# A change to a kernel

A Trainium2 kernel in raw Bass. Each change is traced through the code before it is run; then its result is given, and at the end why.

## The inputs

The reference program's inputs, by name, type and shape:

~~~text
x: float32 [2, 512, 128]
ctx_1024: float32 [2, 77, 128]
mask_BxS2_ik0: int32 [2, 77]
L0_xattn_Wq: float32 [128, 128]
L0_xattn_Wk: float32 [128, 128]
L0_xattn_Wv: float32 [128, 128]
L0_xattn_Wo: float32 [128, 128]
L0_ffn_ln1_w: float32 [128]
L0_ffn_ln1_b: float32 [128]
L0_ffn_q_w: float32 [128, 128]
L0_ffn_q_b: float32 [128]
L0_ffn_k_w: float32 [128, 128]
L0_ffn_k_b: float32 [128]
L0_ffn_v_w: float32 [128, 128]
L0_ffn_v_b: float32 [128]
L0_ffn_o_w: float32 [128, 128]
L0_ffn_o_b: float32 [128]
L0_ffn_ln2_w: float32 [128]
L0_ffn_ln2_b: float32 [128]
L0_ffn_router_w: float32 [128, 16]
L0_ffn_fc1_w: float32 [16, 128, 512]
L0_ffn_fc1_b: float32 [16, 512]
L0_ffn_fc2_w: float32 [16, 512, 128]
L0_ffn_fc2_b: float32 [16, 128]
L1_xattn_Wq: float32 [128, 512]
L1_xattn_Wk: float32 [128, 512]
L1_xattn_Wv: float32 [128, 512]
L1_xattn_Wo: float32 [512, 128]
L1_xattn_bo: float32 [128]
L1_ffn_Wqkv: float32 [384, 128]
L1_ffn_bqkv: float32 [384]
L1_ffn_Wo: float32 [128, 128]
L1_ffn_bo: float32 [128]
L1_ffn_g1: float32 [128]
L1_ffn_be1: float32 [128]
L1_ffn_g2: float32 [128]
L1_ffn_be2: float32 [128]
L1_ffn_Wg: float32 [8, 128]
L1_ffn_W1: float32 [8, 128, 512]
L1_ffn_b1: float32 [8, 512]
L1_ffn_W2: float32 [8, 512, 128]
L1_ffn_b2: float32 [8, 128]
L2_xattn_Wq: float32 [1024, 128]
L2_xattn_Wk: float32 [1024, 128]
L2_xattn_Wv: float32 [1024, 128]
L2_xattn_Wu: float32 [128, 1024]
L2_xattn_bu: float32 [128]
L2_xattn_qn_w: float32 [64]
L2_xattn_qn_b: float32 [64]
L2_xattn_kn_w: float32 [64]
L2_xattn_kn_b: float32 [64]
L2_ffn_norm1_w: float32 [128]
L2_ffn_norm2_w: float32 [128]
L2_ffn_wq: float32 [128, 128]
L2_ffn_wk: float32 [128, 128]
L2_ffn_wv: float32 [128, 128]
L2_ffn_wo: float32 [128, 128]
L2_ffn_router_w: float32 [128, 8]
L2_ffn_sh_gate: float32 [128, 256]
L2_ffn_sh_up: float32 [128, 256]
L2_ffn_sh_down: float32 [256, 128]
L2_ffn_e_gate: float32 [8, 128, 256]
L2_ffn_e_up: float32 [8, 128, 256]
L2_ffn_e_down: float32 [8, 256, 128]
L3_xattn_Wq: float32 [1024, 128]
L3_xattn_Wk: float32 [1024, 128]
L3_xattn_Wv: float32 [1024, 128]
L3_xattn_Wo: float32 [128, 1024]
L3_xattn_bo: float32 [128]
L3_ffn_gate_v: float32 [8, 128]
L3_ffn_gate_g: float32 [8]
L3_ffn_gate_b: float32 [8]
L3_ffn_w1_v: float32 [8, 512, 128]
L3_ffn_w1_g: float32 [8, 512]
L3_ffn_b1: float32 [8, 512]
L3_ffn_w2_v: float32 [8, 128, 512]
L3_ffn_w2_g: float32 [8, 128]
L3_ffn_b2: float32 [8, 128]
~~~

## The kernel

This version passes the check below. Parts that the changes do not touch are left out, as marked.

~~~python
from contextlib import ExitStack
import numpy as np
import concourse.bass as bass
from concourse import mybir
ALU = mybir.AluOpType
ACT = mybir.ActivationFunctionType
F32 = mybir.dt.float32
BF16 = mybir.dt.bfloat16
I32 = mybir.dt.int32
AX_X = mybir.AxisListType.X
P = 128
B = 2
S = 512
TB = S // P
NT = B * TB
KV = 77
BANK = 512
# ... lines 18 to 25 left out
    dict(G=1, H=16, dh=8, mask=True, qk_norm=False, bias=False),
    dict(G=4, H=8, dh=64, mask=False, qk_norm=False, bias=True),
    dict(G=8, H=16, dh=64, mask=False, qk_norm=True, bias=True),
    dict(G=8, H=16, dh=64, mask=False, qk_norm=False, bias=True),
]
MOE = [
    dict(E=16, C=4, act=ACT.Gelu, W=1028),
    dict(E=8, C=4, act=ACT.Relu, W=1028),
    dict(E=8, C=2, act=ACT.Silu, W=768),
    dict(E=8, C=4, act=ACT.Silu, W=1028),
]
CAPACITY = 2 * -(-B * S // 16)
E0 = 16
SLOTS = E0 * CAPACITY
TILES1 = B * S // P + 8 - 1
ROWS_OUT = B * S + TILES1 * P
# ... lines 42 to 124 left out
def expert_layout(inp):
    up = lambda w: w
    down = lambda w: w.reshape(w.shape[0], -1, P, P).transpose(0, 2, 1, 3).reshape(w.shape[0], P, -1)
    bias = lambda v: v.reshape(v.shape[0], 4, P).transpose(0, 2, 1)
# ... lines 129 to 143 left out
def program(nc, x, mask, packed, experts, rows, zeros, out, answers, sorted_out, tokens_in, parts_q, parts_k, at):
    ctx = ExitStack()
    with ctx:
        def sb(name, shape, dt=F32):
# ... lines 148 to 162 left out
        wexp = sb("wexp", [P, 2, 1028])
# ... lines 164 to 168 left out
        small = sb("small", [P, 4, 64])
        arena = sb("arena", [P, ARENA])
# ... lines 171 to 173 left out
        tile_e = sb("tile_e", [P, 24], I32)
# ... lines 175 to 181 left out
        def bank(n, lo, hi, rows=P):
            return psum[0:rows, n * BANK + lo:n * BANK + hi]
        def take(sizes):
            views, a = {}, 0
            for name, n in sizes.items():
                views[name] = arena[:, a:a + n]
                a += n
            assert a <= ARENA, a
            return views
        def two(v):
            return v.rearrange("p (j n) -> p j n", j=2)
        X = take(dict(qT=8192, E=4 * CHUNKED, PT=3 * CHUNKED, sq=2048, xn=NT * P))
        X2 = take(dict(qT=8192, qn=4096, qsq=4096, kn=2048, gap=768, E=4 * CHUNKED, PT=3 * CHUNKED))
# ... lines 195 to 206 left out
        U = take(dict(P=16 * S, q=8 * S, k=8 * S, v0=TB * HS * 32, top=32, mp=48, rest=16, xn=S, lg=NT * 16, gap=32,
# ... lines 208 to 217 left out
        spare = wexp[:, :, :].rearrange("p s n -> p (s n)")
# ... lines 219 to 222 left out
        H = take(dict(qkv=NT * 384, prod=4 * S, sc=128, cc=NT * P))
        M = take(dict(h=2 * 2048, s=2048, w2n=1024, s2=8 * P, diag=8 * P, gv=P, gwT=8, ga=P, gb=P, gc=P,
                      m12=256, pre=256, tot=16, mk=256, gT=NT * P, gates=NT * 16))
        logits, xn_moe = U["lg"], values_out_all[:, 1280:1280 + NT * P]
# ... lines 227 to 229 left out
        s1_all, s2_col = n_sum[:, 0:32], n_sum[:, 32:40]
        hT, sg, w2n = two(M["h"]), two(M["s"]), two(M["w2n"])
        D = take(dict(past_M=12032, w=2 * 1028, xin=4 * P, xe=2 * P, h=2 * 512, y=4 * P, back=16 * P, loc=256, slot=64))
        ranks, row_sums = D["xin"][:, 0:P], D["xin"][:, 2 * P:2 * P + 64]
# ... lines 234 to 239 stand in the diff
        in_held = [sem(f"in_held{n}") for n in range(5)]
        dve_step, pool_step = sems("dve_step pool_step")
        x_stat, x_rstd, x_xn, x_xTp, x_xT = sems("x_stat x_rstd x_xn x_xTp x_xT")
        kn_ps, kn_ok, kT_ps, k_ps, v_ps, k_own, v_own = sems("kn_ps kn_ok kT_ps k_ps v_ps k_own v_own")
# ... lines 244 to 259 left out
        m_stat, m_rstd, m_xn, m_xTp, m_xT, lg_ps, lg_ok = sems("m_stat m_rstd m_xn m_xTp m_xT lg_ps lg_ok")
# ... lines 261 to 266 left out
        w0_in = [sem(f"w0_in{n}") for n in range(4)]
        d_stored = [sem(f"d_stored{n}") for n in range(4)]
        d_back = [sem(f"d_back{n}") for n in range(4)]
        slots_ok, d_hot = sems("slots_ok d_hot")
        d_T, d_xe, d_H, d_h, d_O, d_y, d_done = sems("d_T d_xe d_H d_h d_O d_y d_done")
        f_stat, f_rstd, f_done = sems("f_stat f_rstd f_done")
        cleared, tiles_ok, sent = sems("cleared tiles_ok sent")
        q_in = [sem(f"q_in{n}") for n in range(4)]
        t1_e, t1_p, t1_av = sems("t1_e t1_p t1_av")
        block = ctx.enter_context(nc.Block())
        def tile(i, j):
            return bass.ds(i * P + j * S, P)
# ... lines 279 to 286 left out
            def then(self, instruction):
                self.n += 1
                instruction.then_inc(self.sem, 1)
                at = self.base + self.n
                self.eng.wait_ge(self.sem, at if self.i is None else self.i * self.per + at)
        AFTER0, HELD0, STORED0, BACK0 = E0, 2 + E0, 16 * (1 + E0 // 4), 16 * 4
# ... lines 293 to 472 left out
        def _(sp):
            sp.dma_start(x_res[:, :].rearrange("p (t d) -> p t d", d=P),
                         x.rearrange("(t p) d -> p t d", p=P)).then_inc(in_x, 16)
            first = 0
            for n, end in enumerate(ends):
                sp.dma_start(held[:, first:end], packed[:, first:end]).then_inc(in_held[n], 16)
                first = end
                if n == 0:
                    sp.dma_start(mask_i[:, :, :], mask).then_inc(in_mask, 16)
            def load(l, e, side):
                W = MOE[l]["W"]
                src = experts[l].rearrange("e p n -> p e n")[:, bass.ds(e, 1), :]
                sp.dma_start(wexp[:, side:side + 1, 0:W], src).then_inc(w_in[side], 16)
            def load0(e, side):
                src = experts[0].rearrange("e p n -> p e n")[:, bass.ds(e, 1), :]
                sp.dma_start(W0[side].unsqueeze(1), src).then_inc(w0_in[side], 16)
            def store_answer(e, side):
                sp.wait_ge(d_y, e + 3)
                dst = answers.rearrange("(e p) d -> p e d", p=P)[:, bass.ds(e, 1), :]
                sp.dma_start(dst, D["y"][:, side * P:(side + 1) * P].unsqueeze(1)).then_inc(d_stored[side], 16)
            def load_ahead(e, side):
                sp.wait_ge(d_O, e + 1)
                load0(e + 4, side)
            def store_split(u, b):
                q_rows = parts_q[u, b].rearrange("(p n) t -> p n t", n=3)
                first = 2 * (B * u + b) + 1
                for n, (k_ready, k_at, q_ready, q_at) in enumerate(((hi_ok, first, hi_ok, first + 1),
                                                                    (k_split, first, q_split, first),
                                                                    (k_split, first + 1, q_split, first + 1))):
                    sp.wait_ge(k_ready, k_at)
                    sp.dma_start(parts_k[u, b, n].rearrange("(p n) t -> p n t", n=3),
                                 k_parts[:, n, :].unsqueeze(1).broadcast_to([P, 3, S])).then_inc(part_out[b], 16)
                    sp.wait_ge(q_ready, q_at)
                    sp.dma_start(q_rows[:, n, :], q_parts[:, n, :]).then_inc(part_out[b], 16)
            def load_group(u, x):
                b, g = divmod(x, 4)
                if x >= 4:
                    sp.wait_ge(ut_ps, t_count(u, "keys", 8 * (x - 4) + 7, 1))
                for n in range(3):
                    rows = slice(24 * n, 24 * n + 24)
                    sp.dma_start(k_ring[rows, x % 4, :, :],
                                 parts_k[u, b, n].rearrange("(h e) t -> e h t", e=24)[:, 4 * g:4 * g + 4, :])\
                      .then_inc(rep_in[x % 4], 16)
                    sp.dma_start(q_ring[rows, x % 4, :, :],
                                 parts_q[u, b].rearrange("(h e) t -> e h t", e=24)[:, 4 * g:4 * g + 4, :])\
                      .then_inc(rep_in[x % 4], 16)
            def load_top(u, x):
                sp.wait_ge(ut_ok, t_count(u, "top", x))
                for j in range(4):
                    sp.dma_start(q_ring[ROWS:ROWS + 3, x % 4, j, :], top_row[3 * j:3 * j + 3, x % 2, :]).then_inc(top_in[x % 2], 16)
            def selfattn(u):
                store_split(u, 0)
                sp.wait_ge(ones_set, u + 1)
                split_stored(sp, u, 0)
                for x in range(4):
                    load_group(u, x)
                for x in range(GROUPS):
                    load_top(u, x)
                    if x == 1:
                        store_split(u, 1)
                        split_stored(sp, u, 1)
# ... lines 534 to 542 left out
            sp.wait_ge(uo_ps, 4 * 2 * GROUPS)
            for side in range(2, 4):
                load0(side, side)
            for e in range(8):
                sp.dma_start(rows3[:, e, :], rows[e]).then_inc(n_in, 16)
            sp.dma_start(tokens_in[B * S:ROWS_OUT, :], zeros).then_inc(cleared, 16)
            with sp.Fori(0, E0 // 4 - 1) as i:
                for k in range(4):
                    load_ahead(i * 4 + k, k)
                    store_answer(i * 4 + k, k)
# ... lines 553 to 575 stand in the diff
                n = MOE[l]["E"] + (l == 2)
                sp.wait_ge(ye_ps, 2 + KB[l])
                if l == 2:
                    selfattn(1)
# ... lines 580 to 582 left out
                with sp.Fori(0, (n - 2) // 2) as i:
                    for side in range(2):
                        sp.wait_ge(ye_ps, i * 4 + (2 + KB[l] + 2 * side + 2))
                        load(l, i * 2 + (side + 2), side)
                if n % 2:
                    sp.wait_ge(ye_ps, 2 + KB[l] + 2 * (n - 2))
                    load(l, n - 1, 0)
            block_done(sp, 8)
            sp.dma_start(out.rearrange("(t p) d -> p t d", p=P),
                         x_res[:, :].rearrange("p (t d) -> p t d", d=P)).then_inc(stored, 16)
            sp.wait_ge(stored, 16)
        @block.gpsimd
        def _(pool):
# ... lines 596 to 599 left out
            def rsqrt(dst, src, ready, at, done):
                pool.wait_ge(ready, at)
                n = src.shape[-1]
                pool.tensor_tensor(dst, src, half[0:src.shape[0], 0:n], ALU.pow).then_inc(done, 1)
# ... lines 604 to 634 left out
            def inverse_norms():
                pool.wait_ge(n_max, 1)
                for v in (s1_all[:, 0:16], s1_all[:, 16:32], s2_col):
                    pool.tensor_tensor(v, v, half[:, 0:v.shape[-1]], ALU.pow).then_inc(n_inv, 1)
            def xattn(l):
                L = XATTN[l]
                all_tokens(x_stat, l + 1, x_rstd)
                if L["bias"]:
# ... lines 643 to 652 left out
                for n in range(HALVES[l]):
# ... lines 654 to 664 left out
                    inv = small[:, n % 4, 16:24].unsqueeze(2).broadcast_to([P, 8, KV])
# ... lines 666 to 690 left out
            def queues():
                pool.wait_ge(slots_ok, 1)
                for side in range(4):
                    pool.wait_ge(d_stored[side], 16 * (1 + E0 // 4))
                for g, n in returns():
                    pool.indirect_dma_start(
                        D["back"][:, n * P:(n + 1) * P], None, answers,
                        bass.IndirectOffsetOnAxis(ap=slot_i[:, n:n + 1], axis=0))\
# ... lines 699 to 721 stand in the diff
                gv = small[0:8, 0, 33:34]
                step.then(pool.tensor_tensor(gv, gv, half[0:8, 0:1], ALU.pow))
                pool.tensor_tensor(gv, gv, w("m3_gate_g"), ALU.mult).then_inc(n_pow, 1)
            def row_norms3():
# ... lines 726 to 729 left out
            def experts3():
                pool.wait_ge(n_s2, 2)
                with pool.Fori(0, 4) as i:
                    for side in range(2):
                        pool.wait_ge(w_in[side], i * 16 + 16 * (WB[3][side] + 1))
                        carry(5 + side)
                        pool.tensor_copy(s1_now[:, side, :], s1_all[:, bass.ds(i * 8 + side * 4, 4)])
                        pool.tensor_tensor(w2n[:, side, :].rearrange("p (c d) -> p c d", d=P),
                                           wexp[:, side, 512:1024].rearrange("p (c d) -> p c d", d=P),
                                           M["s2"][:, bass.ds(i * 256 + side * P, P)].unsqueeze(1).broadcast_to([P, 4, P]),
                                           ALU.mult).then_inc(w2n_ok, 1)
            for l in range(4):
# ... lines 742 to 744 left out
                elif l != 3:
# ... lines 746 to 750 left out
                elif l == 1:
# ... lines 752 to 756 left out
                elif l == 3:
# ... lines 758 to 761 left out
        def _(act):
# ... lines 763 to 946 left out
            def gating(l):
                E_ = MOE[l]["E"]
# ... lines 949 to 961 left out
            def turned_gates(l):
                E_ = MOE[l]["E"]
                act.wait_ge(gT_ps, [1, 2, 0, 3][l])
                act.activation(gatesT[0:E_, :], psum[0:E_, GB[l] * BANK:(GB[l] + 2) * BANK], ACT.Copy).then_inc(gT_ok, 1)
            def experts(l):
                m = MOE[l]
                n, func = m["E"], m["act"]
                def hidden(e, side, b):
# ... lines 970 to 975 left out
                    for c in range(4):
# ... lines 977 to 979 left out
                        kw = dict(bias=wexp[:, side, 1024 + c:1025 + c])
# ... lines 981 to 999 left out
                if l == 2:
                    for b in range(B):
                        hidden(n, 0, b)
# ... lines 1003 to 1017 stand in the diff
                block_done(act, 7)
                act.activation(M["gv"][0:8, :], w("m3_gate_v"), ACT.Square, accum_out=small[0:8, 0, 32:33]).then_inc(n_gv, 1)
                act.wait_ge(n_gvT, 1)
# ... lines 1021 to 1025 left out
            def experts0():
                def activate(e, side, i):
                    act.wait_ge(d_H, e + 1)
                    act.wait_ge(w0_in[side], i * 16 + 16)
                    for c in range(4):
                        last = act.activation(D["h"][:, side % 2 * BANK + c * P:side % 2 * BANK + (c + 1) * P],
                                              bank(2 + side % 2, c * P, (c + 1) * P), ACT.Gelu,
                                              bias=W0[side][:, 1024 + c:1025 + c])
                    last.then_inc(d_h, 1)
                act.preload_act_table(ACT.Gelu)
                def gates_turned(e, side, i):
                    if isinstance(e, int) and e == E0 - 3:
# ... lines 1038 to 1043 left out
            for l in range(4):
# ... lines 1045 to 1047 left out
                elif l == 3:
# ... lines 1049 to 1056 left out
                elif l == 1:
                    experts1()
                else:
                    experts(l)
        @block.vector
        def _(dve):
# ... lines 1063 to 1065 left out
            dve.sem_inc(d_xe, 2)
            dve.sem_inc(x_done, 2)
            dve.sem_inc(d_y, 2)
# ... lines 1069 to 1075 left out
            def carry(j):
                dve.memset(small[:, j, 63:64], 0.0)
# ... lines 1078 to 1113 left out
            def centre_weights():
                held_in(dve, 3)
                for v in (by_head(w("x2_wq")), by_head(w("x2_wk"))):
                    step.then(dve.tensor_reduce(small[:, 1, 0:16], v, AX_X, ALU.add))
                    step.then(dve.tensor_scalar(small[:, 1, 16:32], small[:, 1, 0:16], 1.0 / 64, None, ALU.mult))
                    step.then(dve.tensor_tensor(v, v, small[:, 1, 16:32].unsqueeze(2).broadcast_to([P, 16, 64]),
                                                ALU.subtract))
                dve.memset(small[:, 1, 63:64], 0.0).then_inc(centred, 1)
# ... lines 1122 to 1173 left out
            def xattn(l):
# ... lines 1175 to 1198 left out
                if L["qk_norm"]:
# ... lines 1200 to 1202 left out
                    dve.wait_ge(x_xTp, 2 * l + 2)
# ... lines 1204 to 1292 left out
            def selfattn(u):
# ... lines 1294 to 1302 left out
                def normalise(x):
# ... lines 1304 to 1306 left out
                    inv = small[:, 2 + x % 2, 0:16].rearrange("p (t j) -> p t j", t=TB).unsqueeze(3)
# ... lines 1308 to 1311 left out
                def projected(b):
                    r_, x_ = (v[:, b * S:(b + 1) * S] for v in (r_res, x_res))
                    dve.wait_ge(us_ps, s_count(u, "project", b))
                    dve.tensor_tensor(r_, r_, bank(s_bank("project", b), 0, BANK), ALU.add).then_inc(us_ok, 1)
                    dve.wait_ge(us_ok, s_count(u, "project", b))
                    if u == 0:
                        step.then(dve.tensor_tensor(tiles(r_), tiles(r_), wide(w("s0_o_b")), ALU.add))
                    dve.tensor_tensor(x_, x_, r_, ALU.add)
# ... lines 1320 to 1323 left out
                def routed(b):
                    E_ = MOE[l]["E"]
                    dve.wait_ge(us_ps, s_count(u, "router", b))
                    dve.tensor_copy(logits[:, b * TB * E_:(b + 1) * TB * E_], bank(s_bank("router", b), 0, TB * E_))\
# ... lines 1328 to 1353 left out
            def experts_input(l, src):
# ... lines 1355 to 1363 left out
                E_ = MOE[l]["E"]
                dve.wait_ge(lg_ps, l // 2 + 1)
                src = bank(XT[l] + 2, 0, NT * E_)
                if l == 3:
                    dve.tensor_tensor(logits[:, 0:NT * E_].rearrange("p (t e) -> p t e", e=E_),
                                      src.rearrange("p (t e) -> p t e", e=E_),
                                      w("m3_gate_b").unsqueeze(1).broadcast_to([P, NT, E_]), ALU.add).then_inc(lg_ok, 1)
                else:
                    dve.tensor_copy(logits[:, 0:NT * E_], src).then_inc(lg_ok, 1)
            def moe_input(l):
                held_in(dve, 4)
                moments(x_res, m_stat)
                norms3()
                experts_input(l, x_res)
            def two_token():
                held_in(dve, 2)
                sc = H["sc"]
                heads = lambda v: v.rearrange("p (n d) -> p n d", d=32)
                qkv = H["qkv"].rearrange("p (b t n) -> p b t n", b=B, t=TB)
                prod = H["prod"].rearrange("p (q k n) -> p q k n", q=B, k=B)
# ... lines 1384 to 1389 stand in the diff
                    last = dve.tensor_tensor(qkv[:, b], raw, w("h_bqkv").unsqueeze(1).broadcast_to([P, TB, 384]), ALU.add)
                step.then(last)
                for j in range(B):
                    for k in range(B):
# ... lines 1394 to 1412 left out
                for b in range(B):
                    r_ = r_res[:, b * S:(b + 1) * S]
                    dve.wait_ge(t_y, b + 1)
                    step.then(dve.tensor_tensor(r_, r_, bank(2 + b, 0, BANK), ALU.add))
                    step.then(dve.tensor_tensor(tiles(r_), tiles(r_), wide(w("h_bo")), ALU.add))
                moments(r_res, m_stat)
                experts_input(1, r_res)
            def norms3():
                dve.wait_ge(n_gv, 1)
                dve.tensor_scalar(small[0:8, 0, 33:34], small[0:8, 0, 32:33], 1e-24, None, ALU.max).then_inc(n_max, 1)
                dve.wait_ge(n_pow, 1)
                dve.tensor_scalar(M["gv"][0:8, :], w("m3_gate_v"), small[0:8, 0, 33:34], None, ALU.mult).then_inc(n_pow, 1)
            def norm_rows3():
                dve.wait_ge(n_ok, 1)
                for n in range(2):
                    for e in range(4 * n, 4 * n + 4):
                        last = dve.tensor_scalar(M["diag"][:, e * P:(e + 1) * P], w("ident"), s2_col[:, e:e + 1], None, ALU.mult)
                    last.then_inc(n_diag, 1)
            def top_mask(dst, src, n, shape):
                bc = lambda v: v.unsqueeze(2).broadcast_to(shape)
                best = small[:, 0, 0:NT] if n == 0 else small[:, 0, 8:16]
                first = small[:, 0, 16:24]
                step.then(dve.tensor_reduce(best, src, AX_X, ALU.max))
                step.then(dve.tensor_tensor(dst, src, bc(best), ALU.is_equal))
                step.then(dve.tensor_tensor(dst, dst, w("firstness", 0, shape[2]).unsqueeze(1).broadcast_to(shape), ALU.mult))
                step.then(dve.tensor_reduce(first, dst, AX_X, ALU.max))
                step.then(dve.tensor_tensor(dst, dst, bc(first), ALU.is_equal))
            def gating(l):
                E_ = MOE[l]["E"]
                shape = [P, NT, E_]
                n = NT * E_
                bc = lambda v: v.unsqueeze(2).broadcast_to(shape)
                t3 = lambda v: v[:, 0:n].rearrange("p (t e) -> p t e", e=E_)
                LG, ga, gb, gc = t3(logits), t3(M["ga"]), t3(M["gb"]), t3(M["gc"])
                G_ = gates[:, :, 0:E_]
                total = small[:, 0, 24:32]
                if l == 3:
                    dve.wait_ge(lg_ok, 2)
                    top_mask(ga, LG, 0, shape)
                    step.then(dve.scalar_tensor_tensor(M["gc"][:, 0:n], M["ga"][:, 0:n], FMIN, logits[:, 0:n], ALU.mult, ALU.add))
                    top_mask(gb, gc, 1, shape)
                    dve.tensor_tensor(G_, ga, gb, ALU.add).then_inc(gate_ok, 1)
                else:
                    m1, m2 = (M["m12"][:, k * n:k * n + n] for k in range(2))
                    top_mask(t3(m1), LG, 0, shape)
                    step.then(dve.scalar_tensor_tensor(M["gc"][:, 0:n], m1, FMIN, logits[:, 0:n], ALU.mult, ALU.add))
                    top_mask(t3(m2), gc, 1, shape)
                    dve.tensor_tensor(gc, LG, bc(small[:, 0, 0:NT]), ALU.subtract).then_inc(g_sub, 1)
# ... lines 1461 to 1464 left out
                if l == 0:
# ... lines 1466 to 1473 left out
                    step.then(dve.tensor_tensor(D["loc"], bank(0, 0, 2 * n), M["mk"], ALU.mult))
                    step.then(dve.tensor_tensor(ranks, D["loc"][:, 0:n], D["loc"][:, n:2 * n], ALU.add))
                    return
                if l == 2:
                    step.then(dve.tensor_reduce(small[:, 0, 0:NT], gc, AX_X, ALU.max))
                    dve.tensor_tensor(gc, gc, bc(small[:, 0, 0:NT]), ALU.subtract).then_inc(g_sub, 1)
# ... lines 1480 to 1486 left out
                if l != 2:
                    add_biases(l)
            def places_in_tiles(n):
                at, first = Z["at"][:, 0:n], Z["first"][:, 0:n]
                slot = small[:, 0, 48:48 + n]
# ... lines 1492 to 1505 left out
            def places1():
                n, E_ = NT * 8, 8
                shape = [P, NT, E_]
                t3 = lambda v: v[:, 0:n].rearrange("p (t e) -> p t e", e=E_)
                e8 = lambda v: v.rearrange("p (e k) -> p e k", k=8)
                square = [P, 8, 8]
                m, pre, ga = t3(M["m12"]), t3(M["pre"]), t3(M["ga"])
                tiles_of, start = small[:, 0, 32:40], small[:, 0, 40:48]
                ended = small[:, 1, 32:40]
                dve.wait_ge(lg_ok, 1)
                top_mask(m, t3(logits), 0, shape)
                step.then(dve.memset(pre[:, 0, :], 0.0))
                for t in range(1, NT):
                    step.then(dve.tensor_tensor(pre[:, t, :], pre[:, t - 1, :], m[:, t - 1, :], ALU.add))
                dve.tensor_tensor(M["tot"][:, 0:E_], pre[:, NT - 1, :], m[:, NT - 1, :], ALU.add).then_inc(g_m, 1)
                dve.tensor_copy(gates[:, :, 0:E_], m).then_inc(gate_ok, 1)
                dve.wait_ge(g_loc, 2)
# ... lines 1523 to 1528 left out
                step.then(dve.tensor_tensor(ga, t3(bank(0, 0, n)), start.unsqueeze(1).broadcast_to(shape), ALU.add))
                step.then(dve.tensor_tensor(ga, ga, m, ALU.mult))
                step.then(dve.tensor_reduce(small[:, 0, 48:56], ga, AX_X, ALU.add))
# ... lines 1532 to 1538 left out
                dve.tensor_tensor(row_i[:, 0:24], row, off, ALU.add).then_inc(slots_ok, 1)
                step.then(dve.tensor_tensor(e8(M["mk"][:, 128:192]), e8(w("r_within")), each, ALU.mult))
                step.then(dve.tensor_reduce(ended, e8(M["mk"][:, 128:192]), AX_X, ALU.add))
                past = M["h"][:, 2048:2240].rearrange("p (j e) -> p j e", e=8)
# ... lines 1543 to 1574 stand in the diff
                dve.wait_ge(gate_ok, [1, 2, 0, 3][l])
                dve.tensor_tensor(acc[:, :], acc[:, :], psum[:, BB[l] * BANK:(BB[l] + 2) * BANK], ALU.add).then_inc(b2_ok, 1)
                dve.wait_ge(b2_ok, [1, 2, 0, 3][l])
            def gates0():
                E_ = E0
                n = NT * E_
                shape = [P, NT, E_]
                bc = lambda v: v.unsqueeze(2).broadcast_to(shape)
                ga = M["ga"][:, 0:n].rearrange("p (t e) -> p t e", e=E_)
                G_ = gates[:, :, 0:E_]
                total = small[:, 0, 24:32]
                q3 = lambda v: v.rearrange("p (n e) -> p n e", e=E_)
                place = D["slot"][:, 0:16]
                step.then(dve.tensor_tensor(q3(M["pre"]), q3(M["mk"]),
                                            w("queue").unsqueeze(1).broadcast_to([P, 2 * NT, E_]), ALU.mult))
                step.then(dve.tensor_tensor(M["pre"], M["pre"], D["loc"], ALU.add))
                step.then(dve.tensor_reduce(place, q3(M["pre"]), AX_X, ALU.add))
                dve.tensor_copy(slot_i[:, 0:16], place).then_inc(slots_ok, 1)
# ... lines 1593 to 1603 left out
                step.then(dve.tensor_reduce(D["slot"][:, 48:64], q3(M["mk"]), AX_X, ALU.add))
            def experts(l):
# ... lines 1606 to 1617 left out
                def gather(e, side, b):
                    dve.wait_ge(ye_ps, e * 2 + (2 + KB[l] + b + 1))
                    dve.wait_ge(acc_ok, e * 2 + (2 + KB[l] + b - 1))
                    for t in range(TB):
                        a = acc[:, b * S + t * P:b * S + t * P + P]
                        last = dve.scalar_tensor_tensor(a, bank(4 + b, t * P, t * P + P),
                                                        gflat[:, bass.ds(e + (b * TB + t) * 16, 1)], a, ALU.mult, ALU.add)
# ... lines 1625 to 1630 left out
            def experts0():
                def features(e, side, i):
                    dve.wait_ge(d_T, e + 1)
                    dve.tensor_scalar(D["xe"][:, side % 2 * P:(side % 2 + 1) * P], bank(side % 2, 0, P),
                                      w("s0_ln2_w"), w("s0_ln2_b"), ALU.mult, ALU.add).then_inc(d_xe, 1)
                def answer(e, side, i):
                    dve.wait_ge(d_O, e + 1)
                    dve.wait_ge(d_stored[side], i * 16 + 16)
                    dve.tensor_copy(D["y"][:, side * P:(side + 1) * P], bank(4 + side % 2, 0, P)).then_inc(d_y, 1)
                def selected(e, side, i):
                    if not isinstance(e, int) or e > 1:
                        dve.wait_ge(d_T, e - 1)
                    dve.tensor_tensor(chosen[side % 2].rearrange("p (t c) -> p t c", c=P),
                                      w("places").unsqueeze(1).broadcast_to([P, NT, P]),
                                      ranks.rearrange("p (t e) -> p t e", e=E0)[:, :, bass.ds(e, 1)].broadcast_to([P, NT, P]),
# ... lines 1646 to 1650 left out
                add_biases(0)
# ... lines 1652 to 1660 left out
                for g in range(2 * B):
                    dve.wait_ge(d_back[g], 16 * 4)
                    for n in [n for group, n in returns() if group == g]:
                        a = x_res[:, n % NT * P:(n % NT + 1) * P]
                        last = dve.scalar_tensor_tensor(a, D["back"][:, n * P:(n + 1) * P], D["slot"][:, 48 + n:49 + n], a,
                                                        ALU.mult, ALU.add)
# ... lines 1667 to 1699 left out
        def _(pe):
            pe.sem_inc(ye_ps, 2)
            ident = w("ident")
            mm, turn = pe.matmul, pe.transpose
            def prep(l):
# ... lines 1705 to 1709 left out
                if l == 1:
                    pe.wait_ge(d_h, 2 + E0)
                    pe.wait_ge(d_y, 2 + E0)
                elif l == 2:
                    pe.wait_ge(d_y, HELD0 + TILES1)
# ... lines 1715 to 1759 left out
                for b, half in parts:
# ... lines 1761 to 1765 left out
                    mm(psum[:, first + HALF:first + CHUNKED], wo[:, 0:P], w("nought"), start=True, stop=True).then_inc(w_ps, 1)
# ... lines 1767 to 1775 left out
            def xattn(l):
# ... lines 1777 to 1788 left out
                for b in range(B):
# ... lines 1790 to 1792 left out
                    last.then_inc(x_xTp, 1)
# ... lines 1794 to 1896 left out
            def selfattn(u):
# ... lines 1898 to 1981 left out
                def router(b):
                    E_ = MOE[l]["E"]
# ... lines 1984 to 2031 left out
            def project(first, src, weights):
                for t in range(NT):
                    last = mm(bank(first + t // TB, t % TB * P, (t % TB + 1) * P), src[:, t * P:(t + 1) * P], weights,
# ... lines 2035 to 2037 left out
            def experts_input(l, src):
# ... lines 2039 to 2041 left out
                E_ = MOE[l]["E"]
                router_w = M["gwT"] if l == 3 else w(f"m{l}_router")
                for t in range(NT):
                    pe.wait_ge(m_xT, (l - 1) + t // TB + 1)
                    last = mm(bank(XT[l] + 2, t * E_, (t + 1) * E_), xT_all[:, t * P:(t + 1) * P], router_w,
# ... lines 2047 to 2051 left out
            def two_token():
# ... lines 2053 to 2057 left out
                for t in range(NT):
                    mm(bank(t, 0, 384), xT_all[:, t * P:(t + 1) * P], w("h_wqkv"), start=True, stop=True).then_inc(qkv_ps, 1)
# ... lines 2060 to 2065 left out
            def norms3():
                held_in(pe, 4)
                pe.wait_ge(n_pow, 2)
                turn(bank(7, 0, 8), M["gv"][0:8, :], ident[0:8, 0:8]).then_inc(n_gvT, 1)
                pe.wait_ge(n_gv, 2)
            def norm_rows3():
                for n in range(2):
                    pe.wait_ge(n_diag, n + 1)
                    mm(bank(4 + n, 0, BANK), w("ones"), M["diag"][:, n * BANK:(n + 1) * BANK],
                       start=True, stop=True).then_inc(n_row, 1)
            def gating(l):
                E_ = MOE[l]["E"]
                if l == 0:
                    pe.wait_ge(g_m, 1)
                    mm(bank(0, 0, 256), w("before"), M["m12"], start=True, stop=True)
                    mm(bank(0, 0, 256), w("ones"), M["pre"], start=False, stop=True, skip_group_check=True)
                    mm(bank(0, P, 256), w("ones"), M["tot"].unsqueeze(1).broadcast_to([P, NT, E_]),
                       start=False, stop=True, skip_group_check=True).then_inc(g_loc, 1)
                elif l != 2:
                    turned_gates(l)
                    biases(l)
            def places1():
                n = NT * 8
                pe.wait_ge(g_m, 2)
                mm(bank(0, n, n + 8), w("ones"), M["tot"][:, 0:8], start=True, stop=True)
                mm(bank(0, 0, n), w("before"), M["m12"][:, 0:n], start=True, stop=True)
                mm(bank(0, 0, n), w("ones"), M["pre"][:, 0:n], start=False, stop=True, skip_group_check=True).then_inc(g_loc, 1)
            def rows_of_tiles(n):
                pe.wait_ge(g_m, 3)
                for i in range(n):
                    last = mm(bank(1, 0, 48), lane_of[:, i, :], place_of[:, i].rearrange("p k j -> p (k j)"),
                              start=(i == 0), stop=(i == n - 1))
                last.then_inc(g_loc, 1)
            def experts1():
                def turned(j):
# ... lines 2101 to 2135 stand in the diff
            def turned_gates(l):
                E_ = MOE[l]["E"]
                n = [1, 2, 0, 3][l]
                pe.wait_ge(gate_ok, n)
                for t in range(NT):
                    last = turn(psum[0:E_, GB[l] * BANK + t * P:GB[l] * BANK + (t + 1) * P], gates[:, t, 0:E_], ident)
                last.then_inc(gT_ps, 1)
            def biases(l):
                E_ = MOE[l]["E"]
                n = [1, 2, 0, 3][l]
                pe.wait_ge(gT_ok, n)
                for t in range(NT):
                    last = mm(psum[:, BB[l] * BANK + t * P:BB[l] * BANK + (t + 1) * P], gatesT[0:E_, t * P:(t + 1) * P],
# ... lines 2149 to 2152 left out
            def experts(l):
                m = MOE[l]
                C = m["C"]
                def hidden(e, side, b):
                    if b == 0:
                        pe.wait_ge(w_in[side], load_count(l, e, side))
                    for c in range(4):
                        if l != 2:
                            pe.wait_ge(h_ok, e * 8 + (HB[l] + 4 * b + c + 1))
                        elif c < 2:
# ... lines 2163 to 2165 left out
                        mm(bank(c, 0, BANK), wexp[:, side, c * P:(c + 1) * P], xT_all[:, b * S:(b + 1) * S],
                           start=True, stop=True).then_inc(h_ps, 1)
                def output(e, side, b):
# ... lines 2169 to 2175 left out
                    for t in range(TB):
                        for c in range(C):
                            down = w2n[:, side, c * P:(c + 1) * P] if l == 3 else wexp[:, side, BANK + c * P:BANK + (c + 1) * P]
                            last = mm(bank(4 + b, t * P, (t + 1) * P), hT[:, b, c * BANK + t * P:c * BANK + (t + 1) * P], down,
# ... lines 2180 to 2184 left out
                else:
                    pe.wait_ge(m_xT, l + 1)
                    pe.wait_ge(lg_ok, l // 2 + 1)
                expert_order(pe, l, hidden, output, lambda late: gating(l) if late else None)
            def experts0():
                def queue(e, side, i):
                    pe.wait_ge(d_hot, e + 1)
                    pe.wait_ge(d_xe, e + 1)
                    for t in range(NT):
                        last = mm(bank(side % 2, 0, P), xn_moe[:, t * P:(t + 1) * P], chosen[side % 2][:, t * P:(t + 1) * P],
                                  start=(t == 0), stop=(t == NT - 1))
                    last.then_inc(d_T, 1)
                def hidden(e, side, i):
                    pe.wait_ge(w0_in[side], i * 16 + 16)
                    pe.wait_ge(d_xe, e + 3)
                    pe.wait_ge(d_h, e + 1)
                    for c in range(4):
                        last = mm(bank(2 + side % 2, c * P, (c + 1) * P), W0[side][:, c * P:(c + 1) * P],
                                  D["xe"][:, side % 2 * P:(side % 2 + 1) * P], start=True, stop=True)
                    last.then_inc(d_H, 1)
                def output(e, side, i):
                    pe.wait_ge(d_h, e + 3)
                    pe.wait_ge(d_y, e + 1)
                    for c in range(4):
                        last = mm(bank(4 + side % 2, 0, P), D["h"][:, side % 2 * BANK + c * P:side % 2 * BANK + (c + 1) * P],
                                  W0[side][:, BANK + c * P:BANK + (c + 1) * P], start=(c == 0), stop=(c == 3))
                    last.then_inc(d_O, 1)
                def gates_turned(e, side, i):
                    if isinstance(e, int) and e == E0 - 3:
# ... lines 2214 to 2234 left out
def kernel(**inputs):
# ... lines 2236 to 2239 left out
    at, first = {}, 0
    for name, block in blocks.items():
        at[name] = (first, block.shape[0], block.shape[1])
# ... lines 2243 to 2258 left out
    tokens_in = nc.dram_tensor("tokens_in", (ROWS_OUT, P), F32, kind="Internal").ap()
# ... lines 2260 to 2265 left out
~~~

## The check

Each version is built for the chip and then run in the instruction-level simulator with its race detector on. The run must end, and the outputs must be finite and agree with the reference within bounds. A version can fail by a data race, a semaphore race, a deadlock, NaN or inf, wrong values, a read of memory that it has not written, or a refusal by the build. The simulator fills memory that was never written with NaN and refuses most reads of bytes that still belong to an earlier tile.

## Change 1, to the kernel above

~~~diff
--- before.py
+++ after.py
@@ -234,6 +234,8 @@
         chosen = [D["back"][:, n * 1024:(n + 1) * 1024] for n in range(2)]
         W0 = [wexp[:, 0, :], wexp[:, 1, :], D["w"][:, 0:1028], D["w"][:, 1028:2056]]
         Z = take(dict(lane=1024, which=2 * 24 * 8, off=24, row=24, at=16, first=16))
+        R = take(dict(past_M=12032, xin=8 * P, xe=2 * P, h=2 * 512, y=4 * P, gap=608, w=8 * 1028))
+        back1 = M["s"][:, 0:NT * P]
         lane_of = Z["lane"].bitcast(BF16).rearrange("p (n c) -> p n c", c=P)
         place_of = Z["which"].bitcast(BF16).rearrange("p (n k j) -> p n k j", k=2, j=24)
         in_x, in_mask, stored, const_ok = sems("in_x in_mask stored const_ok")
@@ -553,23 +555,16 @@
             for k in range(4):
                 store_answer(E0 - 4 + k, k)
             def queues1():
-                def weights(j):
-                    e = sp.value_load(tile_e[0:1, j:j + 1], min_val=0, max_val=7)
-                    src = experts[1].rearrange("e p n -> p e n")[:, bass.ds(e, 1), :]
-                    sp.dma_start(W0[j % 4].unsqueeze(1), src).then_inc(w0_in[j % 4], 16)
+                sp.wait_ge(x_xTp, 2 * B)
+                for e in range(8):
+                    sp.dma_start(R["w"][:, e * 1028:(e + 1) * 1028], experts[1][e]).then_inc(w0_in[e % 4], 16)
                 sp.wait_ge(m_xn, 2 + B)
                 sp.dma_start(tokens_in[0:B * S, :].rearrange("(t p) d -> p t d", p=P),
                              r_res[:, :].rearrange("p (t d) -> p t d", d=P)).then_inc(sent, 16)
-                sp.wait_ge(tiles_ok, 1)
-                for j in range(4):
-                    weights(j)
-                for j in range(TILES1 - 4):
-                    sp.wait_ge(d_O, AFTER0 + j + 1)
-                    weights(j + 4)
                 for side in range(4):
                     sp.wait_ge(d_back[side], BACK0 + 16 * len(range(side, TILES1, 4)))
                 for b in range(B):
-                    sp.dma_start(D["back"][:, b * S:(b + 1) * S].rearrange("p (t d) -> p t d", d=P),
+                    sp.dma_start(back1[:, b * S:(b + 1) * S].rearrange("p (t d) -> p t d", d=P),
                                  sorted_out[b * S:(b + 1) * S, :].rearrange("(t p) d -> p t d", p=P)).then_inc(d_stored[b], 16)
             queues1()
             for l in range(2, 4):
@@ -699,23 +694,25 @@
                         .then_inc(d_back[g], 16)
             def queues1():
                 def fetch(j):
-                    if j >= 4:
-                        pool.wait_ge(d_T, AFTER0 + j - 3)
-                    pool.indirect_dma_start(D["xin"][:, j % 4 * P:(j % 4 + 1) * P], None, tokens_in,
+                    if j >= 8:
+                        pool.wait_ge(d_T, AFTER0 + j - 7)
+                    elif j >= 4:
+                        pool.wait_ge(q_in[j % 4], 16)
+                    pool.indirect_dma_start(R["xin"][:, j % 8 * P:(j % 8 + 1) * P], None, tokens_in,
                                             bass.IndirectOffsetOnAxis(ap=row_i[:, j:j + 1], axis=0)).then_inc(q_in[j % 4], 16)
                 def deliver(j):
                     pool.wait_ge(d_y, HELD0 + j + 1)
                     pool.indirect_dma_start(sorted_out, bass.IndirectOffsetOnAxis(ap=row_i[:, j:j + 1], axis=0),
-                                            D["y"][:, j % 4 * P:(j % 4 + 1) * P], None).then_inc(d_back[j % 4], 16)
+                                            R["y"][:, j % 4 * P:(j % 4 + 1) * P], None).then_inc(d_back[j % 4], 16)
                 pool.wait_ge(cleared, 16)
                 pool.wait_ge(sent, 16)
                 pool.wait_ge(slots_ok, 2)
-                for j in range(4):
+                for j in range(8):
                     fetch(j)
                 for j in range(TILES1):
                     deliver(j)
-                    if j + 4 < TILES1:
-                        fetch(j + 4)
+                    if j + 8 < TILES1:
+                        fetch(j + 8)
             def router_norm3():
                 held_in(pool, 4)
                 pool.wait_ge(n_max, 2)
@@ -1003,15 +1000,18 @@
                 act.preload_act_table(ACT.Exp)
             def experts1():
                 turned_gates(1)
+                for side in range(4):
+                    act.wait_ge(w0_in[side], 16 * (E0 // 4 + 2))
+                act.wait_ge(tiles_ok, 1)
                 for j in range(TILES1):
-                    act.wait_ge(w0_in[j % 4], 16 * (E0 // 4 + j // 4 + 1))
+                    at = act.value_load(tile_e[0:1, j:j + 1], min_val=0, max_val=7 * 1028)
                     if j >= 2:
                         act.wait_ge(d_O, AFTER0 + j - 1)
                     act.wait_ge(d_H, AFTER0 + j + 1)
                     for c in range(4):
-                        last = act.activation(D["h"][:, j % 2 * BANK + c * P:j % 2 * BANK + (c + 1) * P],
+                        last = act.activation(R["h"][:, j % 2 * BANK + c * P:j % 2 * BANK + (c + 1) * P],
                                               bank(2 + j % 2, c * P, (c + 1) * P), ACT.Relu,
-                                              bias=W0[j % 4][:, 1024 + c:1025 + c])
+                                              bias=R["w"][:, bass.ds(at + (1024 + c), 1)])
                     last.then_inc(d_h, 1)
             def norms3():
                 held_in(act, 4)
@@ -1384,6 +1384,7 @@
                 moments(x_res, a_stat)
                 dve.wait_ge(a_rstd, SELF_AT[1] + 1)
                 scaled(r_res, x_res, done=h0_ok)
+                centre_weights()
                 for b in range(B):
                     dve.wait_ge(qkv_ps, (b + 1) * TB)
                     raw = psum[:, b * TB * BANK:(b + 1) * TB * BANK].rearrange("p (t n) -> p t n", n=BANK)[:, :, 0:384]
@@ -1543,32 +1544,37 @@
                 step.then(dve.tensor_tensor(past, ended.unsqueeze(1).broadcast_to([P, 24, 8]),
                                             w("r_tile").unsqueeze(2).broadcast_to([P, 24, 8]), ALU.is_le))
                 step.then(dve.tensor_reduce(small[:, 2, 0:24], past, AX_X, ALU.add))
-                dve.tensor_scalar(tile_e[:, 0:24], small[:, 2, 0:24], 7.0, None, ALU.min).then_inc(tiles_ok, 1)
+                dve.tensor_scalar(tile_e[:, 0:24], small[:, 2, 0:24], 7.0, 1028.0, ALU.min, ALU.mult).then_inc(tiles_ok, 1)
             def experts1():
                 def features(j):
-                    dve.wait_ge(d_T, AFTER0 + j + 1)
+                    at = dve.value_load(tile_e[0:1, j:j + 1], min_val=0, max_val=7 * 1028)
                     if j >= 2:
                         dve.wait_ge(d_H, AFTER0 + j - 1)
-                    dve.tensor_copy(D["xe"][:, j % 2 * P:(j % 2 + 1) * P], bank(j % 2, 0, P)).then_inc(d_xe, 1)
+                    dve.tensor_copy(wexp[:, j % 2, 0:BANK], R["w"][:, bass.ds(at, BANK)])
+                    dve.wait_ge(d_T, AFTER0 + j + 1)
+                    dve.tensor_copy(R["xe"][:, j % 2 * P:(j % 2 + 1) * P], bank(j % 2, 0, P)).then_inc(d_xe, 1)
                 def answer(j):
                     dve.wait_ge(d_O, AFTER0 + j + 1)
                     if j >= 4:
                         dve.wait_ge(d_back[j % 4], BACK0 + 16 * (j // 4))
-                    dve.tensor_copy(D["y"][:, j % 4 * P:(j % 4 + 1) * P], bank(4 + j % 2, 0, P)).then_inc(d_y, 1)
+                    dve.tensor_copy(R["y"][:, j % 4 * P:(j % 4 + 1) * P], bank(4 + j % 2, 0, P)).then_inc(d_y, 1)
                 places1()
-                centre_weights()
-                dve.wait_ge(sent, 16)
-                add_biases(1)
+                dve.wait_ge(tiles_ok, 1)
+                for side in range(4):
+                    dve.wait_ge(w0_in[side], 16 * (E0 // 4 + 2))
                 features(0)
                 features(1)
                 for j in range(TILES1):
                     if j + 2 < TILES1:
                         features(j + 2)
                     answer(j)
+                    if j == 3:
+                        dve.wait_ge(sent, 16)
+                        add_biases(1)
                 for b in range(B):
                     r_ = r_res[:, b * S:(b + 1) * S]
                     dve.wait_ge(d_stored[b], STORED0 + 16)
-                    step.then(dve.tensor_tensor(r_, r_, D["back"][:, b * S:(b + 1) * S], ALU.add))
+                    step.then(dve.tensor_tensor(r_, r_, back1[:, b * S:(b + 1) * S], ALU.add))
             def add_biases(l):
                 acc = r_res if l == 1 else x_res
                 dve.wait_ge(b2_ps, [1, 2, 0, 3][l])
@@ -2101,35 +2107,42 @@
                     pe.wait_ge(q_in[j % 4], 16 * (j // 4 + 1))
                     if j >= 2:
                         pe.wait_ge(d_xe, HELD0 + j - 1)
-                    turn(bank(j % 2, 0, P), D["xin"][:, j % 4 * P:(j % 4 + 1) * P], ident).then_inc(d_T, 1)
+                    turn(bank(j % 2, 0, P), R["xin"][:, j % 8 * P:(j % 8 + 1) * P], ident).then_inc(d_T, 1)
                 def hidden(j):
-                    pe.wait_ge(w0_in[j % 4], 16 * (E0 // 4 + j // 4 + 1))
                     pe.wait_ge(d_xe, HELD0 + j + 1)
                     if j >= 2:
                         pe.wait_ge(d_h, HELD0 + j - 1)
                     for c in range(4):
-                        last = mm(bank(2 + j % 2, c * P, (c + 1) * P), W0[j % 4][:, c * P:(c + 1) * P],
-                                  D["xe"][:, j % 2 * P:(j % 2 + 1) * P], start=True, stop=True)
+                        last = mm(bank(2 + j % 2, c * P, (c + 1) * P), wexp[:, j % 2, c * P:(c + 1) * P],
+                                  R["xe"][:, j % 2 * P:(j % 2 + 1) * P], start=True, stop=True)
                     last.then_inc(d_H, 1)
                 def output(j):
                     pe.wait_ge(d_h, HELD0 + j + 1)
                     if j >= 2:
                         pe.wait_ge(d_y, HELD0 + j - 1)
                     for c in range(4):
-                        last = mm(bank(4 + j % 2, 0, P), D["h"][:, j % 2 * BANK + c * P:j % 2 * BANK + (c + 1) * P],
-                                  W0[j % 4][:, BANK + c * P:BANK + (c + 1) * P], start=(c == 0), stop=(c == 3))
+                        last = mm(bank(4 + j % 2, 0, P), R["h"][:, j % 2 * BANK + c * P:j % 2 * BANK + (c + 1) * P],
+                                  R["w"][:, bass.ds(first_of[j] + (BANK + c * P), P)], start=(c == 0), stop=(c == 3))
                     last.then_inc(d_O, 1)
+                def place_read(j):
+                    first_of[j] = pe.value_load(tile_e[0:1, j:j + 1], min_val=0, max_val=7 * 1028)
+                first_of = {}
                 places1()
                 turned_gates(1)
                 rows_of_tiles(NT)
                 biases(1)
-                pe.wait_ge(slots_ok, 2)
+                for side in range(4):
+                    pe.wait_ge(w0_in[side], 16 * (E0 // 4 + 2))
+                pe.wait_ge(tiles_ok, 1)
+                place_read(0)
+                place_read(1)
                 turned(0)
                 turned(1)
                 hidden(0)
                 for j in range(TILES1):
                     if j + 2 < TILES1:
                         turned(j + 2)
+                        place_read(j + 2)
                     if j + 1 < TILES1:
                         hidden(j + 1)
                     output(j)
~~~

### Trace

1. The diff, hunk by hunk.
 - Layout: adds `R` (past_M 12032, xin 8*P, xe, h, y, gap 608, w 8*1028) over `arena`, and `back1` over `M["s"]`.
 - SP: all eight expert rows go to `R["w"]` with two increments per `w0_in[e % 4]`; the wait is `x_xTp >= 2 * B`; the per-tile loads go; the return lands in `back1`.
 - Pool: `xin` ring of 8, semaphores still `q_in[j % 4]`.
 - ACT: four weight waits, a register load from `tile_e`, bias from `R["w"]` at a register offset.
 - DVE: `centre_weights()` moves into `two_token`; `tile_e` holds e*1028; the up-weights are copied into `wexp[:, j % 2, 0:512]`; `add_biases(1)` moves to j == 3.
 - PE: up-weights from `wexp`, down-weights from `R["w"]`.

2. Space. `R` sums to 12032 + 1024 + 256 + 1024 + 512 + 608 + 8224 = 23680 columns. `D` sums to 12032 + 2056 + 512 + 256 + 1024 + 512 + 2048 + 256 + 64 = 18760. `U` starts with 16*512 + 8*512 + 8*512 = 16384 and goes on. `X` has 8192 + 2048 + 1024 plus 7*CHUNKED. ARENA and CHUNKED are in left-out lines, so the limit cannot be formed; `take` asserts it. The deliberate 608 gap places `w` at 12032+1024+256+1024+512+608 = 15456, ending at 23680. The printed lines do not show that this exceeds ARENA.

3. What does `w` at 15456..23680 overlay? In `D`: w 12032..14088, xin 14088..14600, xe 14600..14856, h 14856..15880, y 15880..16392, back 16392..18440, loc 18440..18696, slot 18696..18760. So `R["w"]` lies over D's h tail, y, back, loc and slot, all used by layer 0. The load waits only on `x_xTp >= 2 * B` = 4, so which event is that? In DVE `xattn(l)` the qk_norm branch has `dve.wait_ge(x_xTp, 2 * l + 2)`, and PE increments `x_xTp` per b in `xattn(l)`: two per layer, so 4 comes from layer 1's cross attention transposes, if B is 2. PE reaches xattn(1) after its layer 0 MoE. The transposes read normalised tokens of x_res, which DVE's moments follow after the layer-0 combine that reads `D["back"]` and `D["slot"]`. So the value 4 follows those reads through `x_stat` and `x_rstd`.

4. Who else uses the columns while the load lands? Layer 1 runs xattn(1) (views X2 or X) then two_token (`H`) then MoE 1 (`M`, `Z`). `X2` has qT 0..8192, qn ..12288, qsq ..16384, kn ..18432, gap 768 ..19200, then E and PT. The load overlaps qsq, kn, E and PT there. XATTN[1] from the list is G=4, H=8, qk_norm=False (the four printed rows are the XATTN list: `mask=True, qk_norm=False`, then this, then `qk_norm=True`). Layer 1 uses `X`: qT 0..8192, E 8192..8192+4*CHUNKED, PT, sq 2048, xn 1024. CHUNKED is `psum[:, first + HALF:first + CHUNKED]`, perhaps 8*77 = 616 to 1024. With 1024, E and PT end at 8192+7168 = 15360, and sq covers 15360..17408, xn 17408..18432. Here the load would start at 15456 and run over sq and xn.

5. Is `X["xn"]` live after the fourth `x_xTp`? The transposes read xn, and the increment is on the second b of layer 1, so xn is dead at that value. No printed line uses `sq`; layer 1 has no qk_norm, and moments finish before xn. The wait's choice matches exactly: `x_xTp` is the last read of `xn`, and the gap of 608 puts `w` past E and PT if those end at or below 15456. That closes for `X`; the layout of E and PT depends on left-out constants. The gap number looks computed for this boundary.

6. `H`: qkv 8*384 = 3072, prod 2048, sc, cc 1024: ends at 6272. `M`: h 4096, s 2048, w2n 1024, s2 1024, diag 1024, gv to gc about 648, m12 256, pre 256, tot 16, mk 256, gT 1024, gates 128. The total is 11800 or so, under 12032, so clear of `R` by `past_M`. `back1` = `M["s"]` at 4096..5120: during layer 1 `past` uses `M["h"][:, 2048:2240]`, and `Z` spans 0..1024 + 384 + 24 + 24 + 32 = 1488. Nothing printed writes `s` in layer 1; `H["prod"]` and sc are done before. The return is stored after the `d_back` waits, thus after all tiles. Layer 2's experts use `sg` = `s` only after DVE has read `back1`, through its x moments.

7. Could `R["xin"]` (12032..13056) and the other small parts clash with earlier users? Fetches wait `slots_ok >= 2`, long after xattn(1). The D stage is dead by then.

8. `xin` ring with shared semaphores. Fetch j = 0..3 raises each `q_in` to 16; j = 4..7 waits `q_in[j % 4] >= 16` first, and so issues only after the earlier one has landed. PE waits `16 * (j // 4 + 1)`. For j = 8, pool waits `d_T >= AFTER0 + 1`, which is tile 0 only, while fetch 4 on `q_in[0]` may still be in flight. Can the two mix? Wait for tile 4 is `q_in[0] >= 32`. Fetch 8 on the same semaphore is issued after `deliver(0)`, which waits `d_y >= HELD0 + 1`, the answer of tile 0. PE's `turned(4)` follows j = 2 in its loop, not tile 0. So at tile 0's answer PE is sure to have turned tiles 0 to 2 only, and nothing orders fetch 4's landing before fetch 8's issue.

9. Is fetch 4's landing implied elsewhere? Pool's own queue: after fetch 7 come deliver(0) and fetch(8). Waits in between are `q_in[0..3] >= 16` (tiles 0..3), `d_y` and `d_T >= AFTER0 + 1`. None has the value 32. The Trainium skill's DMA page states that two DMAs in flight sharing one semaphore let the wait be met by partial increments of the later one: the 16 engines post separately. So PE's `q_in[0] >= 32` can be met by a mixture of fetch 4 and fetch 8. TILES1 = 8 + 7 = 15, so j = 8..14 exist and each has this shape.

10. Does the old code avoid it? Old fetch j + 4 waited `d_T >= AFTER0 + j - 3`, where that tile's turn had already waited for the same `q_in`'s previous count. So the old code kept one in flight per semaphore, and the new branch `if j >= 8` drops exactly that, while `elif j >= 4` keeps it. The elif covers only 4..7. For a middle trip, fetch 9 shares `q_in[1]` with fetch 5; its waits are `d_y >= HELD0 + 2` and `d_T >= AFTER0 + 2`. PE's output(1) precedes turned(4), so no ordering with fetch 5 either. Answer(1) needs output(1), issued in iteration 1 after turned(3).

11. Could the same indirect DMA queue give completion order? The DMA page says that two DMAs through one engine or queue are not ordered in writes, and completion is known only by semaphore. A detector that records wait against increments would see a wait for 32 satisfiable by increments of fetch 4 or 8 without order.

12. Remaining places. Up-copy into `wexp[:, j % 2]`: it waits `d_H >= AFTER0 + j - 1`, hidden(j - 2) finished; the copy precedes the `xe` copy whose `d_xe` increment is on the later DVE instruction. PE waits `d_xe >= HELD0 + j + 1`. DVE is strict FIFO in order, and the vector page warns only about reads on the same engine, while completion order holds for the later increment. First copies overwrite W0 sides 0 and 1, whose layer-0 readers are done. The SP loads of layer 2 into `wexp` begin after the `d_back` waits.

13. `w0_in` counts: layer 0 gives 4 per side, then two per side, 16*(4+2) = 96, with all completions awaited before use; both loads per side are in flight together, but only the full total is awaited. `centre_weights` raises `centred` earlier in the DVE order, and its `step` use is sequential; `small[:, 1]` is not shown in use by others there. `tile_e` of up to 7196 is exact, and the readers wait `tiles_ok`.

14. Weighing: the firm finding is the shared `q_in` for j >= 8, present on every schedule as an unordered pair of increments. The layout limits and the `x_xTp` guard close or stay unseen. The forecast is a semaphore race on `q_in`.

Verdict before the run: it fails with a semaphore race (chance of passing: 14 in 100).

### Result

The version failed with a data race.

~~~text
RaceCondition: Single-core race (core 0)
WRITE(arena) without proper synchronization with prior op WRITE(arena) that updates w0_in3 to 80, but this WRITE only waited on w0_in3 >= 64. The prior op is SDMA packets on HWDGE queue of SP (qSPDynamicHW) engines 0,1,2,3,4,5,6,7,8,9,10,11,12,13,14,15 (#143 on engine 0).
Prior Instruction I-275 :  SP DMACopy out=[dt.float32@arena_set+18540:[[23680, 128], [1, 1028]]] in=[dt.float32@experts1_set+394752:[[1028, 128], [1, 1028]]] queue=qSPDynamicHW mode=Copy oob_is_err=True cce_op=AluOpType.bypass single_packet=False ant_dge_precooked=True  update:S[w0_in3]+=16
Current Instruction I-4367 : DVE TensorCopy wait:S[lg_ps]>=1 out=[dt.float32@arena_set+19040:[[23680, 128], [1, 64]]] in=[dt.float32@psum_set+3072:[[4096, 128], [1, 64]]]  update:S[lg_ok]++1
~~~

## Trying a fix

The prior write is SP's load of expert 3: `R["w"]` starts at 15456, and 15456 + 3 * 1028 = 18540, so it fills 18540..19568 and raises `w0_in3` to 80. The current write is the layer 1 `tensor_copy` into `logits`, which is `U["lg"]`, at 19040..19104. DVE knows only `w0_in3 >= 64`. A wait by DVE would not help, since the logits would then destroy weights. The new `R` line set this off. `R` fills the arena's 23680 columns, so the repair moves layer 1's 64 logits to `M["gc"]`, columns 9608..9736, and `places1` reads them there. No printed layer 1 line uses `gc`. Step 8's slip also stands: fetch 8 may raise `q_in[0]` while fetch 4 is in flight, so every fetch from 4 needs the earlier count.

~~~diff
--- before.py
+++ after.py
@@ -697,6 +697,6 @@
                     if j >= 8:
                         pool.wait_ge(d_T, AFTER0 + j - 7)
-                    elif j >= 4:
-                        pool.wait_ge(q_in[j % 4], 16)
+                    if j >= 4:
+                        pool.wait_ge(q_in[j % 4], 16 * (j // 4))
                     pool.indirect_dma_start(R["xin"][:, j % 8 * P:(j % 8 + 1) * P], None, tokens_in,
                                             bass.IndirectOffsetOnAxis(ap=row_i[:, j:j + 1], axis=0)).then_inc(q_in[j % 4], 16)
@@ -1370,5 +1370,5 @@
                                       w("m3_gate_b").unsqueeze(1).broadcast_to([P, NT, E_]), ALU.add).then_inc(lg_ok, 1)
                 else:
-                    dve.tensor_copy(logits[:, 0:NT * E_], src).then_inc(lg_ok, 1)
+                    dve.tensor_copy(M["gc"][:, 0:NT * E_], src).then_inc(lg_ok, 1)
             def moe_input(l):
                 held_in(dve, 4)
@@ -1515,5 +1515,5 @@
                 ended = small[:, 1, 32:40]
                 dve.wait_ge(lg_ok, 1)
-                top_mask(m, t3(logits), 0, shape)
+                top_mask(m, t3(M["gc"]), 0, shape)
                 step.then(dve.memset(pre[:, 0, :], 0.0))
                 for t in range(1, NT):
~~~

The layer 1 logits now lie below `past_M`'s end at 12032, apart from every weight load, and their write and read use one view. Fetch j is issued only after all earlier increments of its `q_in` have arrived, so PE's counts are unambiguous, and those fetches need nothing later. The risks are a left-out layer 1 line that still reads `logits`, another left-out view over `R`, and the bank of the biases, which `add_biases(1)` now reads later. Chance of passing: 76 in 100.

The patched version passed the check.

The run confirms that moving the logits, together with the fetch wait, leaves nothing that the check rejects; it was not run on a chip. The patch cures the overlap and keeps the change. The `q_in` hunk was not run alone, so the pass does not prove it needed. It gives up some overlap: fetch 8 and later ones, and the deliveries behind them on Pool, wait for the fetch four earlier to land.

## Why change 1 failed

Contents live at once need separate columns; ordering two writes to the same bytes saves only the later one. Before the change `D` ended at 18760, short of the logits. By the Trainium skill's DMA page, two DMAs in flight must not share a semaphore whose partial count is awaited; the old `d_T` wait kept them apart.

On a chip the same code could give wrong values: logits can overwrite weights read through `first_of[j]`, or weights can overwrite logits before `top_mask` reads them.

The trace in hindsight. The place no step visited is `logits, xn_moe = U["lg"], ...`. Step 2 began adding `U` to 16384 and stopped at "goes on". Steps 3 to 6 then treated `X`, `X2`, `D`, `H`, `M` and `Z` as the only other views of the arena to check, and step 6 found `H` and `M` clear of `R["w"]` and looked for no other user of its columns in layer 1. The printed sizes before `lg` (16384, v0, 32, 48, 16, 512) start it at 16992 plus v0 of 128 columns per `HS`. That lies past 15456, and inside `w` unless `HS` exceeds about 50; the message's 19040 gives 16.

Step 6 also miscounted: gv to gc is 520 columns and `M` ends at 11672. Step 5's guess about the gap fails too: with arena rows of 23680 columns, the gap of 608 makes `w` end at the arena's end. `X2` has to fit in those columns, which holds CHUNKED to 640, so E and PT of `X` end by 12672, well before 15456.

Steps 8 and 9 hold by the DMA page, and so does step 10 but for an index (old `fetch(j)`, not fetch j + 4, waited `AFTER0 + j - 3`): fetch 8 could share `q_in[0]` with fetch 4 still in flight. The patched version lacks this fault, because it waits `16 * (j // 4)` before each fetch from j = 4 on. The check was not run with this fault alone; the reported race is a different one, so step 14 forecast the wrong race.

To carry over. When a new view of a shared arena is filled early, list every name over those columns that is still written or read until the view's last use, including names defined through another layer's layout such as `U["lg"]`.
